# A change to a kernel

A Trainium2 kernel in raw Bass. Each change is traced through the code before it is run; then its result is given, and at the end why.

## The inputs

From the reference program:

~~~python
kernel_name = 'mk_decoder_postln_d1_seqx_r4_4b40fe'
~~~

The reference program's inputs, by name, type and shape:

~~~text
x: float32 [4, 1024, 256]
ctx_1024: float32 [4, 64, 256]
L0_attn_Wq: float32 [256, 256]
L0_attn_bq: float32 [256]
L0_attn_Wk: float32 [256, 256]
L0_attn_bk: float32 [256]
L0_attn_Wv: float32 [256, 256]
L0_attn_bv: float32 [256]
L0_attn_Wo: float32 [256, 256]
L0_attn_bo: float32 [256]
L0_xattn_Wq: float32 [256, 256]
L0_xattn_bq: float32 [256]
L0_xattn_Wkv: float32 [512, 256]
L0_xattn_bkv: float32 [512]
L0_xattn_Wo: float32 [256, 256]
L0_xattn_bo: float32 [256]
L0_ffn_ln1_w: float32 [256]
L0_ffn_ln1_b: float32 [256]
L0_ffn_w_qkv: float32 [256, 768]
L0_ffn_w_proj: float32 [256, 256]
L0_ffn_ln2_w: float32 [256]
L0_ffn_ln2_b: float32 [256]
L0_ffn_gate_w: float32 [256, 8]
L0_ffn_gate_b: float32 [8]
L0_ffn_w1: float32 [8, 256, 1024]
L0_ffn_w2: float32 [8, 1024, 256]
~~~

## The kernel

This version passes the check below. Parts that the changes do not touch are left out, as marked.

~~~python
from contextlib import ExitStack
import numpy as np
import concourse.bass as bass
from concourse import mybir
F32 = mybir.dt.float32
BF16 = mybir.dt.bfloat16
I32 = mybir.dt.int32
U32 = mybir.dt.uint32
ALU = mybir.AluOpType
ACT = mybir.ActivationFunctionType
AX = mybir.AxisListType
ds = bass.ds
B, S, D, H = 4, 1024, 256, 16
# ... lines 14 to 16 left out
NT = B * TPB
# ... lines 18 to 30 left out
def project_and_attend(nc, ctx, t, dram):
    def sb(name, shape, dt=F32):
        return ctx.enter_context(nc.sbuf_tensor("sb_m_" + name, shape, dt))
    def sem(name):
        return ctx.enter_context(nc.semaphore("m_" + name))
# ... lines 36 to 39 left out
    ps, pz, ident, v_all, y_all = t["ps"], t["pz"], t["ident"], t["v_all"], t["y_all"]
# ... lines 41 to 93 left out
    with nc.Block() as block:
# ... lines 95 to 180 left out
        def _(pe):
            pe.wait_ge(w_in, 48)
            def turn_tiles(b):
                if b > 0:
                    pe.wait_ge(xs_done, b)
                for n in range(TPB):
                    for k in range(KT):
                        tr = pe.transpose(ps[2 * (n // 4) + k][:, n % 4 * P:(n % 4 + 1) * P],
                                          xs[:, n, k * P:(k + 1) * P], ident[:, :])
# ... lines 190 to 203 left out
            def values(b, i):
# ... lines 205 to 209 left out
                bank = ps[(4, 5, 6, 5)[i // 2] if last else 4 + i // 2]
                for k in range(KT):
                    mm = pe.matmul(bank[:, i % 2 * D:(i % 2 + 1) * D], xT[b % 2][:, k, i * P:(i + 1) * P],
# ... lines 213 to 224 left out
            def slot(s, par, it, edge):
# ... lines 226 to 285 left out
                def maxima():
# ... lines 287 to 293 left out
                    pe.matmul(maxima_bank(s)[0:TPB, 0:P], mx[:, (par - 1) % 2, :],
                              ident[:, :], start=True, stop=True).then_inc(mxT_done, 1)
                def results():
# ... lines 297 to 303 left out
                    for r in range(2):
                        for c in range(0, P, 32):
                            tr = pe.matmul(ps[rotating("yT")][c:c + 32, r * P:(r + 1) * P],
                                           y_raw[:, r * P + c:r * P + c + 32], ident[:, :], start=True, stop=True,
# ... lines 308 to 337 left out
        def _(act):
# ... lines 339 to 352 left out
            def take_values(b, bank, first, banks):
                act.activation(v_all[:, b * H:(b + 1) * H, first:first + 2 * banks, :],
                               pz[:, bank:bank + banks, :].rearrange("p q (r h d) -> p h (q r) d", r=2, h=H),
# ... lines 356 to 476 left out
def autocorrelation(nc, ctx, t, dram):
    def sb(name, shape, dt=F32):
        return ctx.enter_context(nc.sbuf_tensor("sb_" + name, shape, dt))
    def sem(name):
        return ctx.enter_context(nc.semaphore(name))
    X, ps, pz = t["X"], t["ps"], t["pz"]
# ... lines 483 to 557 left out
    BANKS = (6, 7, 4, 5)
    SEQ = (2, 3, 6, 7, 0, 4, 1, 5)
    CHUNKS = ((2, 4, 4), (0, 1, 6), (1, 2, 8))
    with nc.Block() as block:
        @block.sync
        def _(sp):
# ... lines 564 to 585 left out
            sp.dma_start(t["ident"][:, :], dram["ident"]).then_inc(t["common_in"], 16)
# ... lines 587 to 599 left out
            sp.wait_ge(t["common_in"], 17)
        @block.gpsimd
        def _(pool):
            pool.memset(t["neg_half"][:, :], -0.5).then_inc(t["common_in"], 1)
# ... lines 604 to 614 left out
        def _(pe):
# ... lines 616 to 640 left out
            def batch(b, last):
# ... lines 642 to 649 left out
                for i, f in enumerate(SEQ):
                    r, q = f // 4, f % 4
                    bank = ps[BANKS[i % 4]]
# ... lines 653 to 656 left out
                    for k in range(KT):
                        mm = pe.matmul(bank[:, :], xfT[:, k, r, q * P:(q + 1) * P], w_qk[:, k, :],
                                       start=(k == 0), stop=(k == KT - 1 and f != 3))
                    if f == 3:
                        mm = pe.matmul(bank[:, :], f0[:, :], b_qk[:, :], start=False, stop=True)
# ... lines 662 to 680 left out
                    pe.matmul(even[:, 0:P - 1], cross[:, 7, cs], inv_even[:, 1, 0:P - 1], start=True, stop=True)
                    pe.matmul(even[:, P - 1:256], cross[:, 3, cs], inv_even[:, 0, :], start=True, stop=False)
                    pe.matmul(even[:, P - 1:256], cross[0:1, 7, cs], inv_even[0:1, 4, :], start=False, stop=True)
                    for h in range(2):
                        mm = pe.matmul(even[:, 256 + h * P:256 + (h + 1) * P], cross[:, 2 + 4 * h, cs], inv_even[:, 2 + h, 0:P],
                                       start=True, stop=True)
                    mm.then_inc(inv_even_done, 1)
                pe.wait_ge(cross_done, 3 * b + 3)
                for c in range(KT):
                    cs = slice(c * P, (c + 1) * P)
                    pe.wait_ge(qk_copied, 8 * b + 7 + c)
                    for r in range(2):
                        for k in range(2):
                            mm = pe.matmul(ps[BANKS[2 + c]][:, r * 256:(r + 1) * 256], cross[:, 4 * r + k, cs],
                                           inv_odd[:, 2 * r + k, :], start=(k == 0), stop=(k == 1))
                    mm.then_inc(inv_odd_done, 1)
            pe.wait_ge(fwd_in, 32)
            turn_back(0)
            forward(0)
            pe.wait_ge(qk_in, 64)
            for b in range(B):
                batch(b, b == B - 1)
            pe.wait_ge(kv_in, 96)
            pe.wait_ge(vwo_copied, B)
            for c in range(KT):
                for k in range(KT):
                    mm = pe.matmul(ps[c][:, 0:B * C], w_kv[:, k, c * P:(c + 1) * P], ctxT[:, k, :],
                                   start=(k == 0), stop=(k == KT - 1))
                mm.then_inc(v_done, 1)
            pe.wait_ge(zeroed, 3)
            for n, b in enumerate((2, 3, 0, 1)):
                if n >= 2:
                    pe.wait_ge(v_copied, KT + n - 1)
                def of_half(row, half):
                    return row.rearrange("p (j q d) -> p j q d", q=2, d=DK)[:, :, half, :]
                for k in range(KT):
                    for half in range(2):
                        pe.matmul(ps[b][C * half:C * half + C, 0:P], ctxT[:, k, b * C:(b + 1) * C],
                                  of_half(w_kv[:, k, D:2 * D], half), start=(k == 0), stop=False)
                for half in range(2):
                    mm = pe.matmul(ps[b][C * half:C * half + C, 0:P], ones_row[:, :], of_half(bias_v[:, :], half),
                                   start=False, stop=True)
                mm.then_inc(v_done, 1)
# ... lines 724 to 729 stand in the diff
            with pe.If(general > 0):
                pe.wait_ge(gen_weights, G)
                for b in range(B):
                    for i in range(1, TPB):
                        n = b * (TPB - 1) + i - 1
                        if n >= 4:
                            pe.wait_ge(gen_added, n - 3)
                        for k in range(KT):
                            mm = pe.matmul(ps[n % 4][:, 0:D], w_sort[:, b * KT + k, i * P:(i + 1) * P],
                                           vwo[:, b * KT + k, :], start=(k == 0), stop=(k == KT - 1))
                        mm.then_inc(gen_y, 1)
                pe.nop()
            pe.wait_ge(weights, 1)
            for b in range(B):
                for k in range(KT):
                    mm = pe.matmul(ps[4 + b][:, 0:D], w_sort[:, b * KT + k, 0:P], vwo[:, b * KT + k, :],
                                   start=(k == 0), stop=(k == KT - 1))
                mm.then_inc(y_done, 1)
        @block.scalar
        def _(act):
            def turned(b):
                for c in range(KT):
                    act.wait_ge(spectrum, 4 * b + 2 * c + 1)
                    act.activation(xfT[:, c, :, 0:256], ps[c][:, :].rearrange("p (r n) -> p r n", r=2),
                                   ACT.Identity).then_inc(spectrum_T, 1)
                    act.wait_ge(spectrum, 4 * b + 2 * c + 2)
                    for h in range(2):
                        act.activation(xfT[:, c, :, 256 + h * P:256 + (h + 1) * P],
                                       ps[2 + c][:, h * 256:(h + 1) * 256].rearrange("p (r n) -> p r n", r=2),
                                       ACT.Identity).then_inc(spectrum_T, 1)
            def batch(b, last):
                need(act, cross_done, 3 * b)
                if last:
                    act.wait_ge(v_in, 80)
                    for c in range(KT):
                        act.wait_ge(v_done, c + 1)
                        act.activation(vT[:, c, :], ps[c][:, 0:B * DK], ACT.Identity, bias=b_v[:, c:c + 1]).then_inc(v_copied, 1)
                for i, f in enumerate(SEQ):
                    act.wait_ge(qk_done, 8 * b + i + 1)
                    act.activation(qk[:, f, :], ps[BANKS[i % 4]][:, :], ACT.Identity).then_inc(qk_copied, 1)
                if not last:
                    turned(b + 1)
                else:
# ... lines 773 to 915 left out
            dve.tensor_scalar(tail[:, 1:2], tail[:, 0:1], EXP_ZERO, None, ALU.is_ge).then_inc(tail_done, 1)
            dve.wait_ge(tail_counted, 1)
            dve.tensor_copy(tail_flag[:, :], ps[7][0:1, 0:1]).then_inc(tail_done, 1)
            dve.wait_ge(exps, 1)
            ch.link(dve.tensor_reduce(wsum[:, :], e8[:, :, :], AX.X, ALU.add))
            ch.link(dve.reciprocal(wrec[:, :], wsum[:, :]))
            dve.wait_ge(zeroed, 2)
            ch.link(dve.tensor_tensor(w_sort[:, :, 0:TOP], e8[:, :, :],
                                      wrec[:, :].unsqueeze(2).broadcast_to([P, G, TOP]), ALU.mult))
            dve.wait_ge(tail_done, 3)
            dve.wait_ge(bo_added, B)
            general = dve.value_load(tail_flag[0:1, 0:1], min_val=0, max_val=P)
            with dve.If(general > 0):
                gs = Chain(dve, sort_steps)
                gs.link(dve.tensor_scalar(neg_m[:, :], m8[:, :, 0], -1.0, None, ALU.mult))
                STEPS = S // TOP
                for g in range(G):
                    with dve.Fori(0, STEPS) as i:
                        st = Chain(dve, sort_steps, 1 + g * STEPS * 2 + i * 2)
                        st.link(dve.max(cur8[:, :], corr[:, g, :]))
                        dve.tensor_copy(w_sort[:, g, ds(i * TOP, TOP)], cur8[:, :])
                        st.link(dve.match_replace(corr[:, g, :], cur8[:, :], corr[:, g, :], LOWEST))
                    dve.sem_inc(sorted_done, 1)
                for g in range(G):
                    dve.wait_ge(gen_exps, g + 1)
                    gs2 = Chain(dve, sort_steps, 1 + G * STEPS * 2 + g)
                    gs2.link(dve.reciprocal(wrec[:, g:g + 1], wsum[:, g:g + 1]))
                    dve.tensor_scalar(w_sort[:, g, :], w_sort[:, g, :], wrec[:, g:g + 1], None,
                                      ALU.mult).then_inc(gen_weights, 1)
                for b in range(B):
                    for i in range(1, TPB):
                        n = b * (TPB - 1) + i - 1
                        dve.wait_ge(gen_y, n + 1)
                        dve.tensor_tensor(X[:, b * TPB + i, :], X[:, b * TPB + i, :], ps[n % 4][:, 0:D],
                                          ALU.add).then_inc(gen_added, 1)
                dve.wait_ge(gen_added, B * (TPB - 1))
                dve.nop()
            dve.sem_inc(weights, 1)
            for b in range(B):
                dve.wait_ge(y_done, b + 1)
                dve.tensor_tensor(X[:, b * TPB, :], X[:, b * TPB, :], ps[4 + b][:, 0:D], ALU.add)
    with nc.Block() as block:
        @block.gpsimd
# ... lines 959 to 964 stand in the diff
    row_stats(dve, ch, tiles, stats, spare, count)
    moments(dve, ch, stats, mv, spare, count)
def row_stats(dve, ch, tiles, stats, spare, count):
    alone(dve, spare)
    for n in range(count):
        last = dve.bn_stats(stats[:, n, :], tiles[:, n, :])
    ch.link(last)
def moments(dve, ch, stats, mv, spare, count):
    alone(dve, spare)
    for n in range(count):
        last = dve.bn_aggr(mv[:, n, :], stats[:, n, :])
    ch.link(last)
    ch.link(dve.tensor_scalar(mv[:, :, 1], mv[:, :, 1], EPS, None, ALU.add))
def cross_attention(nc, ctx, t, dram):
    def sb(name, shape, dt=F32):
        return ctx.enter_context(nc.sbuf_tensor("sb_b_" + name, shape, dt))
    def sem(name):
        return ctx.enter_context(nc.semaphore("b_" + name))
    X, ps, pz, ident, neg_half = t["X"], t["ps"], t["pz"], t["ident"], t["neg_half"]
    w_q, w_o, bias_q, bias_o = t["cross_wq"], t["cross_wo"], t["cross_bq"], t["cross_bo"]
    C = dram["ctxT"].shape[1] // B
    HP = H // 2
    kblk = t["kblk_mem"][:, :, :].rearrange("p (c b) n -> p c b n", c=KT)
    vblk = t["vblk_mem"][:, :, 0:HP * 2 * DK].rearrange("p b (j w) -> p b j w", w=2 * DK)
    GT = 4
    NG = NT // GT
    assert TPB == 2 * GT and HP == 8 and KT == 2
    stats = sb("stats", [P, GT, 6])
    mv = sb("mv", [P, 2, GT, 2])
    rstd = sb("rstd", [P, 2, GT])
    shift = sb("shift", [P, 2, GT])
    stats_c = sb("stats_c", [P, GT, 6])
    mv_c = sb("mv_c", [P, GT, 2])
    rstd_c = sb("rstd_c", [P, GT])
    shift_c = sb("shift_c", [P, GT])
    ones_pair = sb("ones_pair", [P, 2 * DK])
    xs = sb("xs", [P, 2, GT, D])
    xT = sb("xT", [P, KT, 2, 2 * P])
    qT = sb("qT", [P, KT, 2, GT * P])
    mx = sb("mx", [P, 2, H])
    pr = sb("pr", [P, 2, H, C])
    prT = sb("prT", [P, 2, HP, P])
    rec = sb("rec", [P, D])
# ... lines 1008 to 1039 left out
    with nc.Block() as block:
# ... lines 1041 to 1045 left out
        def _(pool):
# ... lines 1047 to 1070 left out
            for n in range(SLOTS):
                g, r = n // GT, n % GT
                if r == 0 and g + 2 < NG:
                    power(g + 2)
                if g + 2 < NG:
# ... lines 1076 to 1081 left out
        def _(pe):
            def piece(p, bank):
                kind, m = p
                if kind == "turn":
                    pe.wait_ge(xs_done, 2 * m + 2)
                    for k in range(KT):
                        for n in range(2):
                            mm = pe.transpose(bank[:, (2 * k + n) * P:(2 * k + n + 1) * P],
                                              xs[:, m // 2 % 2, m % 2 * 2 + n, k * P:(k + 1) * P], ident[:, :])
                else:
                    part = int(kind == "query1")
                    pe.wait_ge(piece_copied, NUMBER["turn", m] + 1)
                    for k in range(KT):
                        mm = pe.matmul(bank[:, 0:2 * P], w_q[:, k, part * P:(part + 1) * P], xT[:, k, m % 2, :],
                                       start=(k == 0), stop=(k == KT - 1))
                mm.then_inc(piece_done, 1)
            def score(n):
                g, r, b = n // GT, n % GT, n // TPB
                if r % 2 == 0:
                    pe.wait_ge(piece_copied, NUMBER["query1", n // 2] + 1)
                need(pe, shifted, n - 1)
                for c in range(KT):
                    for half in range(2):
                        rows = slice(64 * half, 64 * half + 64)
                        mm = pe.matmul(ps[2 * (n % 2) + half][:, c * 256:(c + 1) * 256], qT[rows, c, g % 2, r * P:(r + 1) * P],
                                       kblk[rows, c, b, :], start=True, stop=True, skip_group_check=True)
                mm.then_inc(scores, 1)
            def turn_weights(n):
                pe.wait_ge(probs, n + 1)
                need(pe, probsT_copied, n)
                for j in range(HP):
                    tr = pe.transpose(ps[4 + j // 4][:, j % 4 * P:(j % 4 + 1) * P],
                                      pr[:, n % 2, 2 * j:2 * j + 2, :].rearrange("p h c -> p (h c)"), ident[:, :])
                tr.then_inc(probsT, 1)
            def products(n):
                pe.wait_ge(probsT_copied, n + 1)
                need(pe, yT_done, n)
                for sums in range(2):
                    for j in range(HP):
                        jj = pair(j)
                        at = 2 * DK * (jj % 4)
                        mm = pe.matmul(ps[6][at:at + 2 * DK, sums * D + jj // 4 * P:sums * D + (jj // 4 + 1) * P],
                                       (vblk[:, n // TPB, jj, :], ones_pair[:, :])[sums], prT[:, n % 2, j, :],
                                       start=True, stop=True, skip_group_check=True)
                mm.then_inc(pv, 1)
            def project(n, bank_used_by):
                pe.wait_ge(yT_done, n + 1)
                if bank_used_by:
                    pe.wait_ge(piece_copied, NUMBER[bank_used_by[-1]] + 1)
                need(pe, out_copied, n)
# ... lines 1132 to 1137 stand in the diff
                piece(p, ps[4 + NUMBER[p] % 4])
            pe.wait_ge(ones_set, 3)
            for n in range(SLOTS):
                if n < NT:
                    score(n)
                turns, queries = pieces_of(n)
                for p in turns:
# ... lines 1145 to 1150 stand in the diff
                    need(pe, out_copied, n - 2)
                    pe.wait_ge(piece_copied, NUMBER[p])
                    piece(p, ps[7])
                if 0 <= n - 1 < NT:
                    products(n - 1)
                if 0 <= n - 2 < NT:
                    project(n - 2, turns + queries)
        @block.scalar
        def _(act):
            def norm(m):
                G, r = m // GT, m % GT
                if r == 0:
                    act.wait_ge(shift_done, G + 1)
                if G >= 2:
                    act.wait_ge(piece_done, NUMBER["turn", (m - 2 * GT) // 2] + 1)
                    act.wait_ge(bo_added, m - 2 * GT + 1)
                act.activation(xs[:, G % 2, r, :], X[:, m, :], ACT.Identity, bias=shift[:, G % 2, r:r + 1],
                               scale=rstd[:, G % 2, r:r + 1]).then_inc(xs_done, 1)
            def take(p, bank):
                kind, m = p
                act.wait_ge(piece_done, NUMBER[p] + 1)
                if kind == "turn":
                    act.activation(xT[:, :, m % 2, :], bank[:, :].rearrange("p (k n) -> p k n", k=KT),
                                   ACT.Identity).then_inc(piece_copied, 1)
                else:
                    part = int(kind == "query1")
                    act.activation(qT[:, part, m // 2 % 2, m % 2 * 2 * P:(m % 2 + 1) * 2 * P], bank[:, 0:2 * P], ACT.Identity,
                                   bias=bias_q[:, part:part + 1]).then_inc(piece_copied, 1)
            def close(c):
                part, own = c % 2, c // 2
                act.wait_ge(close_shift, c + 1)
                for r in range(GT):
                    m = part * GT + r
                    act.activation((X, t["xs_c"])[own][:, m, :], X[:, m, :], ACT.Identity, bias=shift_c[:, r:r + 1],
                                   scale=rstd_c[:, r:r + 1]).then_inc(x_done, 1)
            for m in range(GT):
                norm(m)
            for p in EARLY:
                take(p, ps[4 + NUMBER[p] % 4])
            for m in range(GT, 2 * GT):
                norm(m)
            for n in range(SLOTS):
                g, r = n // GT, n % GT
# ... lines 1194 to 1207 left out
                if g + 2 < NG:
# ... lines 1209 to 1216 left out
        def _(dve):
# ... lines 1218 to 1259 left out
            for n in range(SLOTS):
# ... lines 1261 to 1263 left out
                if r == 0 and g + 2 < NG:
# ... lines 1265 to 1273 left out
                if g + 3 < NG:
# ... lines 1275 to 1280 left out
def project_qkv(nc, ctx, t, dram):
    def sb(name, shape, dt=F32):
        return ctx.enter_context(nc.sbuf_tensor("sb_c_" + name, shape, dt))
    def sem(name):
        return ctx.enter_context(nc.semaphore("c_" + name))
    X, ps, pz, ident, neg_half, v_all = t["X"], t["ps"], t["pz"], t["ident"], t["neg_half"], t["v_all"]
# ... lines 1287 to 1302 left out
    with nc.Block() as block:
# ... lines 1304 to 1337 left out
        def _(pe):
            pe.wait_ge(w_in, 48)
            with pe.Fori(0, B) as b:
                pe.wait_ge(xs_done, 2 * b + 1)
                for n in range(TPB):
                    for k in range(KT):
                        tr = pe.transpose(ps[2 * (n // 4) + k][:, n % 4 * P:(n % 4 + 1) * P],
                                          xs[:, n, k * P:(k + 1) * P], ident[:, :])
# ... lines 1346 to 1425 left out
def self_attention(nc, ctx, t, dram):
    def sb(name, shape, dt=F32):
        return ctx.enter_context(nc.sbuf_tensor("sb_m_" + name, shape, dt))
    def sem(name):
        return ctx.enter_context(nc.semaphore("m_" + name))
    ps, pz, ident, v_all, y_all = t["ps"], t["pz"], t["ident"], t["v_all"], t["y_all"]
# ... lines 1432 to 1465 left out
    with nc.Block() as block:
# ... lines 1467 to 1517 left out
        def _(pe):
            pe.wait_ge(set_up, 3)
            def slot(s, par, it, edge):
# ... lines 1521 to 1578 left out
                def maxima():
# ... lines 1580 to 1584 left out
                    pe.matmul(ps[rotating("mxT")][0:TPB, 0:P], mx[:, (par - 1) % 2, :],
                              ident[:, :], start=True, stop=True).then_inc(mxT_done, 1)
                def results():
# ... lines 1588 to 1594 left out
                    for r in range(2):
                        for c in range(0, P, 32):
                            tr = pe.matmul(ps[rotating("yT")][c:c + 32, r * P:(r + 1) * P],
                                           y_raw[:, r * P + c:r * P + c + 32], ident[:, :], start=True, stop=True,
# ... lines 1599 to 1670 left out
def gate(nc, ctx, t, dram):
    def sb(name, shape, dt=F32):
        return ctx.enter_context(nc.sbuf_tensor("sb_g_" + name, shape, dt))
    def sem(name):
        return ctx.enter_context(nc.semaphore("g_" + name))
    X, ps, pz, ident, neg_half, y_all, logits = (t[n] for n in (
        "X", "ps", "pz", "ident", "neg_half", "y_all", "logits"))
    E = dram["gate_w"].shape[1]
    GT = 4
    NG = NT // GT
    assert TPB == 2 * GT and E == NG
# ... lines 1682 to 1707 left out
    with nc.Block() as block:
        @block.sync
        def _(sp):
# ... lines 1711 to 1714 left out
            for g in range(NG):
# ... lines 1716 to 1719 left out
                sp.wait_ge(zs_done, g + 1)
                sp.dma_start(z_rows, zs[:, g % 2, :, :]).then_inc(z_stored[g % 2], 16)
                sp.dma_start(t["w2"][:, g, :, :], dram["w2"][g].rearrange("(k p) n -> p k n", p=P)).then_inc(t["w2_in"], 16)
            for q in z_stored:
                sp.wait_ge(q, 16 * NG // 2)
            sp.wait_ge(stored, 16 * NG)
        @block.gpsimd
        def _(pool):
            for g in range(NG):
                need(pool, zs_done, g - 1)
                pool.wait_ge(var_done, g + 1)
                pool.tensor_tensor(rstd[:, g % 2, :], mv[:, g % 2, :, 1], neg_half[:, 0:GT], ALU.pow).then_inc(rstd_done, 1)
        @block.tensor
        def _(pe):
            def turn(g):
                pe.wait_ge(ys_done, g + 1)
                need(pe, yT_copied, g)
                for n in range(GT):
                    for k in range(KT):
                        tr = pe.transpose(ps[k][:, n * P:(n + 1) * P], ys[:, g % 2, n, k * P:(k + 1) * P], ident[:, :])
                tr.then_inc(yT_done, 1)
            def project(g):
                pe.wait_ge(yT_copied, g + 1)
                for n in range(GT):
                    if n % 2 == 0:
                        need(pe, res_done, 2 * g - 1 + n // 2 if g else 0)
                    for k in range(KT):
                        mm = pe.matmul(ps[2 + n // 2][:, n % 2 * D:(n % 2 + 1) * D], yT[:, g % 2, k, n * P:(n + 1) * P],
                                       w[:, k, :], start=(k == 0), stop=(k == KT - 1))
                    if n % 2 == 1:
                        mm.then_inc(out_done, 1)
            def turn_normed(g):
                pe.wait_ge(zs_done, g + 1)
                need(pe, zT_copied, 2 * g)
                for n in range(GT):
                    for k in range(KT):
                        tr = pe.transpose(ps[4 + k][:, n * P:(n + 1) * P], zs[:, g % 2, n, k * P:(k + 1) * P], ident[:, :])
                tr.then_inc(zT_done, 1)
            def score(g):
                pe.wait_ge(zT_copied, 2 * g + 2)
                need(pe, logits_copied, g)
                for n in range(GT):
                    for k in range(KT):
# ... lines 1763 to 1777 stand in the diff
        def _(act):
            def gather(g):
                need(act, yT_done, g - 1)
                act.activation(ys[:, g % 2, :, :].rearrange("p n (h d) -> p h n d", h=H),
                               y_all[:, g // 2 * H:(g // 2 + 1) * H, g % 2 * GT:(g % 2 + 1) * GT, :],
                               ACT.Identity).then_inc(ys_done, 1)
            def take(g):
                act.wait_ge(yT_done, g + 1)
                need(act, out_done, 2 * g - 2)
                act.activation(yT[:, g % 2, :, :], pz[:, 0:2, :], ACT.Identity).then_inc(yT_copied, 1)
            gather(0)
            gather(1)
            take(0)
            act.wait_ge(w_in, 16 * len(loads))
            for g in range(NG + 2):
                if g + 1 < NG:
                    take(g + 1)
                if 0 <= g - 1 < NG:
                    need(act, logits_done, g - 2)
                    act.wait_ge(zT_done, g)
                    for k in range(KT):
                        act.activation(zT[:, (g - 1) % 2, k, :], ps[4 + k][:, :], ACT.Identity,
                                       bias=ln_b[:, k:k + 1], scale=ln_w[:, k:k + 1]).then_inc(zT_copied, 1)
                if g + 2 < NG:
                    gather(g + 2)
        @block.vector
        def _(dve):
            def residual(g, j):
                rows = X[:, g * GT + 2 * j:g * GT + 2 * j + 2, :]
                out = ps[2 + j][:, :].rearrange("p (r d) -> p r d", r=2)
                dve.wait_ge(out_done, 2 * g + j + 1)
                dve.tensor_tensor(x3[:, g % 2, 2 * j:2 * j + 2, :], rows, out, ALU.add).then_inc(x3_done, 1)
                dve.scalar_tensor_tensor(out=rows, in0=rows, scalar=2.0, in1=out,
                                         op0=ALU.mult, op1=ALU.add).then_inc(res_done, 1)
            def statistics(g):
                dve.wait_ge(x3_done, 2 * g + 2)
                layer_stats(dve, Chain(dve, dve_steps, 3 * g), x3[:, g % 2, :, :], stats, mv[:, g % 2, :, :], spare, GT)
                dve.sem_inc(var_done, 1)
            def norm(g):
                need(dve, z_stored[g % 2], 16 * (g // 2))
                need(dve, zT_done, g - 1)
                dve.wait_ge(rstd_done, g + 1)
                for n in range(GT):
# ... lines 1821 to 1824 left out
            for g in range(NG + 2):
                if g < NG:
                    residual(g, 0)
                if 0 <= g - 1 < NG:
                    norm(g - 1)
                if g < NG:
# ... lines 1831 to 1836 left out
def route(nc, ctx, t, dram):
    def sb(name, shape, dt=F32):
        return ctx.enter_context(nc.sbuf_tensor("sb_r_" + name, shape, dt))
    def sem(name):
        return ctx.enter_context(nc.semaphore("r_" + name))
    ps, ident, logits, owner, token_from, token_to = (t[n] for n in (
        "ps", "ident", "logits", "owner", "token_from", "token_to"))
    E = dram["gate_w"].shape[1]
    J = dram["slot"].shape[1]
    before, prefer, count, token, slot_no = (t["tables"][n] for n in ("before", "prefer", "count", "token", "slot"))
# ... lines 1847 to 1857 left out
    place = sb("place", [P, E, NT])
    total_i = sb("total_i", [P, E], I32)
    blocks_i = sb("blocks_i", [P, E], I32)
    blocks = sb("blocks", [P, E])
    blocks_until = sb("blocks_until", [P, E])
    base = sb("base", [P, E])
    reached = sb("reached", [P, E])
    owner_col = sb("owner_col", [P, 1])
    row = sb("row", [P, NT])
    row_i = sb("row_i", [P, NT], I32)
    in_block_i = sb("in_block_i", [P, NT], I32)
    in_block = sb("in_block", [P, NT], BF16)
    block_at = sb("block_at", [P, NT], BF16)
    left = sb("left", [P, NT])
    left_i = sb("left_i", [P, NT], I32)
    part_i = sb("part_i", [P, 2, NT], I32)
    part = sb("part", [P, 2, NT], BF16)
    own_slot = sb("own_slot", [P, J])
    places = sb("places", [P, P, CH], BF16)
    block_starts = sb("block_starts", [P, J, NT], BF16)
    at_block = sb("at_block", [P, J, NT], BF16)
    left_at = sb("left_at", [P, 2, J, NT], BF16)
    at_place = sb("at_place", [P, P, NT], BF16)
    low = sb("low", [P, J])
    found = sb("found", [P, J])
    spare_slot = sb("spare_slot", [P, J])
    moved = sb("moved", [P, J])
    ones_set, tables_made, owner_done, hot_done, counted, steps, at_done, found_done = (sem(n) for n in (
        "ones_set", "tables_made", "owner_done", "hot_done", "counted", "steps", "at_done", "found_done"))
    assert B * S + J * P < 1 << 16 and J <= P and B * S <= 256 * 256
    with nc.Block() as block:
        @block.sync
        def _(sp):
            sp.wait_ge(owner_done, 2)
            for j in range(len(w1_in) - 1):
                e = sp.value_load(owner[0:1, j:j + 1], min_val=0, max_val=E - 1)
                sp.dma_start(w1[:, j, :, :], dram["w1"][ds(e, 1), :, :].rearrange("o (k p) n -> p (o k) n", p=P)).then_inc(w1_in[j], 16)
        @block.gpsimd
        def _(pool):
            pool.memset(every[:, :], 1.0).then_inc(ones_set, 1)
            pool.memset(going_on[:, :, :], 1.0).then_inc(ones_set, 1)
            pool.wait_ge(ones_set, 2)
            pool.memset(going_on[:, :, 0:1], 0.0).then_inc(ones_set, 1)
            pool.wait_ge(tables_in, TABLES)
# ... lines 1902 to 1907 stand in the diff
                      start=True, stop=False)
            pe.wait_ge(hot_done, 2)
            pe.matmul(ps[1][:, 0:E], every[:, :], until[:, :, NT - 1], start=True, stop=True).then_inc(counted, 1)
            pe.matmul(ps[0][:, 0:E * NT], every[:, :], until[:, :, :].rearrange("p e n -> p (e n)"),
# ... lines 1912 to 1923 stand in the diff
            act.activation(block_starts[:, :, :], count[:, 0:J].unsqueeze(2).broadcast_to([P, J, NT]),
                           ACT.Identity, scale=float(P)).then_inc(tables_made, 1)
            act.activation(places[:, :, :], count[:, :].unsqueeze(2).broadcast_to([P, P, CH]),
                           ACT.Identity).then_inc(tables_made, 1)
        @block.vector
        def _(dve):
            dve.wait_ge(tables_in, TABLES)
            ch = Chain(dve, steps)
            def over_e(ap):
                return ap.unsqueeze(1).broadcast_to([P, E, NT])
            def over_n(ap):
                return ap.unsqueeze(2).broadcast_to([P, E, NT])
            ch.link(dve.tensor_reduce(best[:, :], logits[:, :, :], AX.X, ALU.max))
            ch.link(dve.tensor_tensor(ranked[:, :, :], logits[:, :, :].rearrange("p n e -> p e n"), over_e(best[:, :]),
                                      ALU.is_equal))
            ch.link(dve.tensor_tensor(ranked[:, :, :], ranked[:, :, :], over_n(prefer[:, :]), ALU.mult))
            ch.link(dve.tensor_reduce(rank[:, :], ranked[:, :, :].rearrange("p e n -> p n e"), AX.X, ALU.max))
            dve.tensor_tensor(hot[:, :, :], over_e(rank[:, :]), over_n(prefer[:, :]), ALU.is_equal).then_inc(hot_done, 1)
            dve.wait_ge(hot_done, 1)
            dve.wait_ge(ones_set, 3)
            dve.tensor_tensor_scan(until[:, :, :].rearrange("p e n -> p (e n)"), going_on[:, :, :].rearrange("p e n -> p (e n)"),
                                   hot[:, :, :].rearrange("p e n -> p (e n)"), 0.0, ALU.mult, ALU.add).then_inc(hot_done, 1)
            ch.link(dve.tensor_scalar(left[:, :], token[:, :], -1.0, float(B * S), ALU.mult, ALU.add))
            ch.link(dve.tensor_copy(left_i[:, :], left[:, :]))
            dve.tensor_scalar(part_i[:, 0, :], left_i[:, :], 8, None, ALU.logical_shift_right)
            ch.link(dve.tensor_scalar(part_i[:, 1, :], left_i[:, :], 255, None, ALU.bitwise_and))
            dve.tensor_copy(part[:, :, :], part_i[:, :, :])
            dve.tensor_scalar(own_slot[:, :], slot_no[:, :], -float(B * S), None, ALU.add)
            dve.wait_ge(counted, 1)
            ch.link(dve.tensor_scalar(total_i[:, :], ps[1][:, 0:E], float(P - 1), None, ALU.add))
            ch.link(dve.tensor_scalar(blocks_i[:, :], total_i[:, :], P.bit_length() - 1, None, ALU.logical_shift_right))
            ch.link(dve.tensor_copy(blocks[:, :], blocks_i[:, :]))
            ch.link(dve.tensor_tensor_scan(blocks_until[:, :], every[:, 0:E], blocks[:, :], 0.0, ALU.mult, ALU.add))
            dve.tensor_scalar(reached[:, :], blocks_until[:, :], token[:, 0:1], None, ALU.is_le)
            ch.link(dve.tensor_tensor(base[:, :], blocks_until[:, :], blocks[:, :], ALU.subtract))
            dve.tensor_reduce(owner_col[:, :], reached[:, :], AX.X, ALU.add).then_inc(owner_done, 1)
            dve.wait_ge(counted, 2)
            ch.link(dve.scalar_tensor_tensor(out=place[:, :, :], in0=over_n(base[:, :]), scalar=float(P),
                                             in1=ps[0][:, 0:E * NT].rearrange("p (e n) -> p e n", e=E),
                                             op0=ALU.mult, op1=ALU.add))
            ch.link(dve.tensor_tensor(ranked[:, :, :], place[:, :, :], hot[:, :, :], ALU.mult))
            ch.link(dve.tensor_reduce(row[:, :], ranked[:, :, :].rearrange("p e n -> p n e"), AX.X, ALU.add))
            dve.wait_ge(counted, 3)
            dve.tensor_scalar(owner[:, :], ps[3][0:1, 0:J], float(E - 1), None, ALU.min).then_inc(owner_done, 1)
# ... lines 1968 to 1990 left out
def experts(nc, ctx, t, dram):
    def sb(name, shape, dt=F32):
        return ctx.enter_context(nc.sbuf_tensor("sb_e_" + name, shape, dt))
    def sem(name):
        return ctx.enter_context(nc.semaphore("e_" + name))
    ps, ident, owner, w2, w2_in, neg_half, token_from, token_to = (t[n] for n in (
        "ps", "ident", "owner", "w2", "w2_in", "neg_half", "token_from", "token_to"))
    E, _, HID = dram["w1"].shape
# ... lines 1999 to 2019 left out
    with nc.Block() as block:
# ... lines 2021 to 2054 left out
            gather_x(0)
            gather_z(2)
            gather_x(1)
            gather_x(2)
            gather_z(W)
            for j in range(J):
                if j + W + 1 < J:
                    gather_z(j + W + 1)
                scatter(j)
                if j + W < J:
                    gather_x(j + W)
            for q in range(W):
                pool.wait_ge(stored[q], 16 * (J // W))
        @block.tensor
        def _(pe):
            def turn(j):
                q = j % W
                pe.wait_ge(z_in[q], 16 * (j // W + 1))
                if j > 0:
                    pe.wait_ge(xT_copied, 2 * j)
                for k in range(KT):
                    tr = pe.transpose(ps[7][:, k * P:(k + 1) * P], z[:, q, k * P:(k + 1) * P], ident[:, :])
                tr.then_inc(xT_done, 1)
            def up(j):
                q = j % W
                pe.wait_ge(xT_copied, 2 * (j + 1))
                pe.wait_ge(w1_in[q], 16 * (j // W + 1))
                for m in range(HT):
                    for k in range(KT):
                        mm = pe.matmul(ps[2 * q + m // 4][:, m % 4 * P:(m % 4 + 1) * P],
                                       w1[:, q, k, m * P:(m + 1) * P], xT[:, q, k, :], start=(k == 0), stop=(k == KT - 1))
                    if m % 4 == 3:
                        mm.then_inc(h_done, 1)
            def owner_of(j):
                return pe.value_load(owner[0:1, j:j + 1], min_val=0, max_val=E - 1)
            def down(j, e):
                q = j % W
                pe.wait_ge(summed, 1 + j)
                for m in range(HT):
                    if m % 4 == 0:
                        pe.wait_ge(h_copied, 2 * j + m // 4 + 1)
                    if m == HT - 2 and j + 1 < J:
                        after = owner_of(j + 1)
                    mm = pe.matmul(ps[6][:, 0:D], hT[:, q, m, :],
# ... lines 2099 to 2105 stand in the diff
            e = owner_of(0)
            for j in range(J):
                if j + 1 < J:
                    up(j + 1)
                if j + 2 < J:
                    turn(j + 2)
                e = down(j, e)
        @block.scalar
        def _(act):
            for j in range(J):
                q = j % W
                for h in range(2):
                    act.wait_ge(h_done, 2 * j + h + 1)
                    act.activation(hT[:, q, 4 * h:4 * h + 4, :], ps[2 * q + h][:, :].rearrange("p (m n) -> p m n", m=4),
                                   ACT.Gelu_apprx_tanh).then_inc(h_copied, 1)
        @block.vector
        def _(dve):
            dve.sem_inc(summed, 1)
            def turned(j, q):
                dve.wait_ge(xT_done, j + 1)
                for k in range(KT):
                    dve.tensor_scalar(xT[:, q, k, :], ps[7][:, k * P:(k + 1) * P], ln_w[:, k:k + 1], ln_b[:, k:k + 1],
                                      ALU.mult, ALU.add).then_inc(xT_copied, 1)
            def result(j, it, q):
                dve.wait_ge(y_done, j + 1)
                dve.wait_ge(x_in[q], 16 * (it + 1))
                dve.tensor_tensor(x[:, q, :], x[:, q, :], ps[6][:, 0:D], ALU.add).then_inc(summed, 1)
                dve.wait_ge(summed, 1 + j + 1)
                alone(dve, spare)
                dve.bn_stats(stats[:, :], x[:, q, :]).then_inc(dve_steps, 1)
                dve.wait_ge(dve_steps, 3 * j + 1)
                alone(dve, spare)
                dve.bn_aggr(mv[:, :], stats[:, :]).then_inc(dve_steps, 1)
                dve.wait_ge(dve_steps, 3 * j + 2)
                dve.tensor_scalar(mv[:, 1:2], mv[:, 1:2], EPS, None, ALU.add).then_inc(dve_steps, 1)
                dve.wait_ge(dve_steps, 3 * j + 3)
                dve.sem_inc(var_done, 1)
                dve.wait_ge(rstd_done, j + 1)
                if it > 0:
                    dve.wait_ge(stored[q], 16 * it)
                dve.tensor_scalar(y[:, q, :], x[:, q, :], mv[:, 0:1], rstd[:, 0:1], ALU.subtract, ALU.mult).then_inc(normed, 1)
            dve.wait_ge(tables_in, 16 * len(t["tables"]))
            turned(0, 0)
            turned(1, 1)
# ... lines 2150 to 2153 left out
def decoder(nc, dram, out):
# ... lines 2155 to 2163 left out
    with ExitStack() as ctx:
        def sb(name, shape, dt=F32):
            return ctx.enter_context(nc.sbuf_tensor(name, shape, dt))
        t = {}
        pz = ctx.enter_context(nc.psum_tensor("banks", [P, 8, 512], F32))
        t["pz"], t["ps"] = pz, [pz[:, i, :] for i in range(8)]
        t["X"] = sb("X", [P, NT, D])
        t["ident"] = sb("ident_sb", [P, P])
        t["neg_half"] = sb("neg_half", [P, TPB])
        t["spare"] = ctx.enter_context(nc.semaphore("spare"))
        t["common_in"] = ctx.enter_context(nc.semaphore("common_in"))
# ... lines 2175 to 2184 left out
        with ExitStack() as attention:
# ... lines 2186 to 2198 left out
            t["w2_in"] = attention.enter_context(nc.semaphore("w2_in"))
            t["tables_in"] = attention.enter_context(nc.semaphore("tables_in"))
            t["tables"] = {name: attention.enter_context(nc.sbuf_tensor("table_" + name, [P, dram[name].shape[1]], F32))
                           for name in ("before", "prefer", "starts", "count", "token", "slot", "ln2_w", "ln2_b")}
# ... lines 2203 to 2233 left out
    return tuple(np.ascontiguousarray(m, np.float32) for m in (
        fwd_odd, np.concatenate([f2, f0, mirror], 0), inv_odd, inv_even.reshape(5 * P, P + 1)))
def kernel(**inputs):
# ... lines 2237 to 2249 left out
    arrays = {
        "fwd_odd": fwd_odd, "fwd_even": fwd_even, "inv_odd": inv_odd, "inv_even": inv_even, "f0": at_zero,
        "head_mask": (p[:, None] // DK == np.arange(TOP)[None]).astype(np.float32),
        "ident": np.eye(P, dtype=np.float32),
# ... lines 2254 to 2256 left out
        "count": np.tile(np.arange(P, dtype=np.float32), (P, 1)),
# ... lines 2258 to 2284 left out
~~~

## The check

Each version is built for the chip and then run in the instruction-level simulator with its race detector on. The run must end, and the outputs must be finite and agree with the reference within bounds. A version can fail by a data race, a semaphore race, a deadlock, NaN or inf, wrong values, a read of memory that it has not written, or a refusal by the build. The simulator fills memory that was never written with NaN and refuses most reads of bytes that still belong to an earlier tile.

## Change 1, to the kernel above

~~~diff
--- before.py
+++ after.py
@@ -724,6 +724,8 @@
             pe.wait_ge(tail_done, 2)
             pe.wait_ge(zeroed, 1)
             pe.matmul(ps[7][0:1, 0:1], tail[:, 1:2], ones[:, :], start=True, stop=True).then_inc(tail_counted, 1)
+            pe.wait_ge(t["common_in"], 17)
+            stay_awake(pe, t["ident"], ps[6], 7)
             pe.wait_ge(tail_done, 3)
             pe.wait_ge(vwo_copied, B)
             general = pe.value_load(tail_flag[0:1, 0:1], min_val=0, max_val=P)
@@ -959,6 +961,9 @@
         def _(pool):
             for signal in (sort_steps, sorted_done, gen_exps, gen_weights, gen_y, gen_added):
                 pool.sem_clear(signal)
+def stay_awake(pe, ident, bank, count):
+    for _ in range(count):
+        pe.matmul(bank[:, 384:512], ident[:, :], ident[:, :], start=True, stop=True)
 def alone(eng, spare):
     eng.sem_inc(spare, 1)
 def layer_stats(dve, ch, tiles, stats, mv, spare, count=TPB):
@@ -1132,6 +1137,7 @@
                 for k in range(KT):
                     mm = pe.matmul(ps[7][:, 0:D], yT[:, n % 2, k, :], w_o[:, k, :], start=(k == 0), stop=(k == KT - 1))
                 mm.then_inc(out_done, 1)
+            stay_awake(pe, ident, ps[0], 24)
             for p in EARLY:
                 if p == EARLY[4]:
                     pe.wait_ge(piece_copied, 1)
@@ -1145,6 +1151,8 @@
                     need(pe, out_copied, n - 2)
                     pe.wait_ge(piece_copied, NUMBER[p])
                     piece(p, ps[7])
+                if n == 1:
+                    stay_awake(pe, ident, ps[4], 10)
                 if 0 <= n - 1 < NT:
                     turn_weights(n - 1)
                 for p in queries:
@@ -1763,15 +1771,21 @@
                         mm = pe.matmul(ps[6][:, n * E:(n + 1) * E], zT[:, g % 2, k, n * P:(n + 1) * P], w_gate[:, k, :],
                                        start=(k == 0), stop=(k == KT - 1))
                 mm.then_inc(logits_done, 1)
+            stay_awake(pe, ident, ps[7], 9)
             turn(0)
+            stay_awake(pe, ident, ps[7], 5)
             pe.wait_ge(w_in, 16 * len(loads))
             for g in range(NG + 2):
                 if g < NG:
                     project(g)
                 if g + 1 < NG:
                     turn(g + 1)
+                if g >= NG:
+                    stay_awake(pe, ident, ps[7], 7)
                 if 0 <= g - 2:
                     score(g - 2)
+                if g == NG:
+                    stay_awake(pe, ident, ps[7], 3)
                 if 0 <= g - 1 < NG:
                     turn_normed(g - 1)
         @block.scalar
@@ -1902,6 +1916,7 @@
             pool.tensor_tensor(before_less[:, :], before[:, :], every[:, :], ALU.subtract).then_inc(ones_set, 1)
         @block.tensor
         def _(pe):
+            stay_awake(pe, ident, ps[7], 8)
             pe.wait_ge(ones_set, 4)
             pe.wait_ge(hot_done, 1)
             pe.matmul(ps[0][:, 0:E * NT], before_less[:, :], hot[:, :, :].rearrange("p e n -> p (e n)"),
@@ -1912,12 +1927,18 @@
                       start=False, stop=True).then_inc(counted, 1)
             pe.wait_ge(owner_done, 1)
             pe.matmul(ps[3][0:1, 0:J], owner_col[:, :], ident[:, 0:J], start=True, stop=True).then_inc(counted, 1)
+            for link in range(13, 21):
+                pe.wait_ge(steps, link)
+                stay_awake(pe, ident, ps[7], 1 if 16 <= link < 20 else 2)
             for n in range(NT):
                 if n % CH == 0:
                     pe.wait_ge(at_done, n // CH + 1)
                 mm = pe.matmul(ps[2][:, 0:2 * J], at_place[:, :, n], left_at[:, :, :, n].rearrange("p q j -> p (q j)"),
                                start=(n == 0), stop=(n == NT - 1))
             mm.then_inc(found_done, 1)
+            for link in range(21, 25):
+                pe.wait_ge(steps, link)
+                stay_awake(pe, ident, ps[7], 1)
         @block.scalar
         def _(act):
             act.wait_ge(tables_in, TABLES)
@@ -2099,7 +2120,9 @@
                                    w2[:, ds(e, 1), m, :].rearrange("p o n -> p (o n)"), start=(m == 0), stop=(m == HT - 1))
                 mm.then_inc(y_done, 1)
                 return after if j + 1 < J else None
+            stay_awake(pe, ident, ps[7], 18)
             turn(0)
+            stay_awake(pe, ident, ps[7], 3)
             up(0)
             turn(1)
             pe.wait_ge(w2_in, 16 * E)
~~~

### Trace

1. Hunks in diff order.
   - Autocorrelation PE: `wait_ge(t["common_in"], 17)`, then 7 matmuls into `ps[6][:, 384:512]`.
   - New function `stay_awake`: identity × identity, columns 384:512 of one bank, `start=True, stop=True`, no increment.
   - Cross attention: 24 matmuls into `ps[0]` before EARLY, and 10 into `ps[4]` at n == 1 before `turn_weights(0)`.
   - Gate: 9, 5, 7 and 3 matmuls into `ps[7]` at four places.
   - Route: 8 into `ps[7]` at the start, then waits on `steps` 13..20 and 21..24, each followed by 1 or 2 matmuls.
   - Experts: 18 into `ps[7]` before `turn(0)`, 3 into `ps[7]` between `turn(0)` and `up(0)`.

2. Operands. `ident` is [128,128] F32 in SBUF and the output is 128 fp32 columns in one bank, legal for TensorE. `t["ident"]` is loaded by `sp.dma_start(t["ident"]...)` (+16), and `neg_half` adds 1. The two printed increments sum to 17, so the new wait needs both. The name `ident` is unpacked from `t` in cross attention, gate, route and experts.

3. Autocorrelation, `ps[6]`. Is anything still reading it? The matmuls stand after `tail_done, 2`, past the batches. DVE is then copying `ps[7][0:1, 0:1]`, a different bank. The next printed use of `ps[6]` is `ps[4 + b]` with b = 2, on PE itself, with `start=True`. The last reads of the batch results are in lines left out; the tail they feed is what `tail_done` reports. No fault is shown.

4. Cross attention, `ps[0]`. The next writer is `score(0)` on PE, and readers need `scores` first. The earlier phase's reads end with its Block; that phase's last `X` additions carry no increment and are used later, so the structure rests on the Block boundary. Nothing in this block reads `ps[0]` before `score(0)`.

5. Cross attention, `ps[4]` at n == 1. EARLY has at least five pieces, and piece 4 goes to `ps[4 + 4 % 4]` = `ps[4]`. Can ACT still be in `take` of piece 4? The wait on `probs` is inside `turn_weights(0)`, after the new matmuls, so it does not help. `score(1)` has r = 1 and waits on no piece. What could close it is a turn in slot 0 or 1: `pe.wait_ge(piece_copied, NUMBER[p])` asks that every lower-numbered piece be copied, piece 4 included. `score(4)` needs query1 of pair 2, whose turn must come in slots 0..3, so an early turn is likely; `pieces_of` is left out. Open, but probably closed.

6. Gate, `ps[7]`. Turns use banks 0 and 1, `project` 2 and 3, `turn_normed` 4 and 5, `score` 6. ACT reads `pz[:, 0:2, :]` and `ps[4 + k]`, and DVE reads `ps[2 + j]`. No printed access uses bank 7. The calls stand between complete functions, so no group in bank 7 is open. Closed.

7. Route waits. Counting `ch.link` in the printed DVE code: best, ranked, ranked, rank = 4; left, left_i, part_i = 7; total_i, blocks_i, blocks, blocks_until, base = 12; place 13, ranked 14, row 15. Link 13 needs `counted` 2, which PE issues earlier. Link 15 comes before `dve.wait_ge(counted, 3)`, and PE issues that matmul before its first new wait. So 13..15 cannot form a cycle. Links 16..24 lie in lines 1968 to 1990, left out. The demand is that 20 comes without `found_done` and that 24 exists. Buffers still unfilled (`row_i`, `in_block_i`, `in_block`, `block_at`, `at_block`; later `low`, `found`, `spare_slot`, `moved`) fit such a split. No fault is shown; bank 7 has no other printed user in route.

8. Experts, first call. The 18 matmuls into `ps[7]` precede `turn(0)`, whose transposes write `ps[7][:, 0:256]` on the same engine. DVE reads the bank only after `dve.wait_ge(xT_done, 1)`. Closed.

9. Experts, second call. `turn(0)` ends with `tr.then_inc(xT_done, 1)`. PE then goes directly to `stay_awake(pe, ident, ps[7], 3)`, writing `ps[7][:, 384:512]` with no wait. On DVE, `turned(0, 0)` passes `xT_done, 1` and reads `ps[7][:, k * P:(k + 1) * P]` for k = 0, 1. Is there an order between them? `pe.wait_ge(xT_copied, 2)` stands only in `up(0)`, after the three matmuls. `tables_in` on DVE concerns tables already awaited in route, so it does not hold DVE back past them.

10. The columns differ (0:256 against 384:512), so no byte is shared. The bank and all four quadrants are the same, however. The Trainium skill's PSUM page states that a TensorE write and a VectorE read of one bank × quadrant at once raise `PSUM_COLLISION` even at disjoint columns, and says to guard by bank. Without the new call, `turn(1)` kept this rule: it waits for `xT_copied` 2 before touching `ps[7]`. The new call bypasses that guard.

11. The time windows meet. DVE is released by the last transpose of `turn(0)`, and the three matmuls are next on PE with nothing between. The gate calls resemble this one, but there bank 7 belongs to no reader; here bank 7 is the bank being read.

12. Weighing. The forecast is a data race in the form of a PSUM bank conflict in experts, on `ps[7]` between the second `stay_awake` and `turned(0, 0)`; no printed wait orders the two. The possible conflict on `ps[4]` in cross attention would come earlier, but it rests on unseen `pieces_of`; the step counts 16..24 are unseen as well. The remaining doubt is whether accesses to disjoint columns of one bank count as a conflict in the check.

Verdict before the run: it fails with a data race (chance of passing: 32 in 100).

### Result

The version failed with a data race.

~~~text
PsumBankConflict: PSUM bank conflict (core 0): DVE READ(banks) and the earlier PE WRITE(banks) both use PSUM bank 7, partitions 0-31, and nothing orders them: the earlier instruction is PE instruction #12776 and engine DVE is only synchronized with PE instructions through #12773.
Prior Instruction I-26288 :  PE Matmult out=[dt.float32@banks_set+3968:[[4096, 128], [1, 128]]] in=[dt.float32@ident_sb_set:[[128, 128], [1, 128]], dt.float32@ident_sb_set:[[128, 128], [1, 128]]] start_tensor_calc=True stop_tensor_calc=True tile_size=(128, 128) tile_position=(0, 0) 
Current Instruction I-29959 : DVE TensorScalarPtr wait:S[e_xT_done]>=1 out=[dt.float32@sb_e_xT_set:[[768, 128], [1, 128]]] in=[dt.float32@banks_set+3584:[[4096, 128], [1, 128]], dt.float32@table_ln2_w_set:[[2, 128], [1, 1]], dt.float32@table_ln2_b_set:[[2, 128], [1, 1]]] op0=AluOpType.mult reverse0=False op1=AluOpType.add reverse1=False apply_transpose=False is_tensor_scalar_addr=False is_scalar_tensor_tensor=False is_tensor_tensor_scan=False negate_second_output=False  update:S[e_xT_copied]++1
~~~

## Trying a fix

Steps 9 to 11 found it: PE #12776 is the third matmul of `stay_awake(pe, ident, ps[7], 3)`, while DVE, released by `e_xT_done`, knows PE only through #12773. Those matmuls need a bank without a waiting reader; `ps[6]` keeps their place and adds no wait.

~~~diff
--- before.py
+++ after.py
@@ -2123,5 +2123,5 @@
             stay_awake(pe, ident, ps[7], 18)
             turn(0)
-            stay_awake(pe, ident, ps[7], 3)
+            stay_awake(pe, ident, ps[6], 3)
             up(0)
             turn(1)
~~~

In experts the printed reader of `ps[6]` is `result`, behind `y_done`, which PE raises in `down`, after these matmuls. `down(0)` opens its group with `start=True` on the same engine, so nothing stale is added. The 18 earlier matmuls precede the transposes that release DVE. The run reached experts without reporting the open `ps[4]` case of cross attention. Left-out lines that use bank 6 are the small remaining risk. Chance of passing: 93 in 100.

The patched version passed the check.

The run confirms that with the three matmuls in `ps[6]` no bank conflict is left under the check; the patched version was not run on a chip. This cures the fault: the matmuls stay between `turn(0)` and `up(0)`, no wait is added, and no part of the change is given up. It also bears out that the calls on `ps[7]` in gate, route and before `turn(0)` needed no edit.

## Why change 1 failed

The deciding rule, from the message and the Trainium skill's PSUM page alike, is that accesses by two engines are guarded by bank × quadrant, not by address. Before the change, `turn(1)` was the next PE write to bank 7, and its wait for `xT_copied` 2 let both DVE reads end first.

On a chip an overlap would raise `PSUM_COLLISION` and can give the reader wrong data (not run).

The trace in hindsight. The forecast was right. Steps 9 and 10 decided it.

Step 9 is wrong in one word: the wait for `xT_copied` 2 does not stand only in `up(0)`, since `turn(1)` waits for it too, as step 10 says. Both stand after the three matmuls, so the conclusion is unchanged. The counts of steps 2 and 7 hold: 1 + 16 = 17 for `common_in`, and links 4, 7, 12, 13, 14, 15 in route.

The result settles the doubt in step 12 whether disjoint columns count. The patched version still has the `ps[4]` calls of step 5 and the route waits of step 7, and it passes, so neither is a fault under the check. Step 5 leaned on the left-out `pieces_of`, step 7 on unseen links 16 to 24, and step 3 partly on left-out readers of `ps[6]`.

To carry over. When filler matmuls are added to keep TensorE busy, check, for each call, whether another engine may be reading or writing any column of the chosen PSUM bank in the same quadrants at that time, especially right after an increment that releases that engine. A wait that stands after the filler does not protect it.
